# A change to a kernel

A Trainium2 kernel in Tile. Each change is traced through the code before it is run; then its result is given, and at the end why.

## The inputs

From the reference program:

~~~python
kernel_name = 'mk_adj_resnorm_d2_adj_768_a76b01'
~~~

The reference program's inputs, by name, type and shape:

~~~text
x: float32 [128, 64, 768]
adj: bool [128, 64, 64]
L0_gnn_W: float32 [12, 768, 64]
L0_gnn_b: float32 [64]
L0_gnn_w_src: float32 [12, 64, 1]
L0_gnn_w_dst: float32 [12, 64, 1]
L0_gnn_H_w: float32 [768, 768]
L0_gnn_H_b: float32 [768]
L1_gnn_Wq: float32 [768, 768]
L1_gnn_bq: float32 [768]
L1_gnn_Wk: float32 [768, 768]
L1_gnn_bk: float32 [768]
L1_gnn_Wv: float32 [768, 768]
L1_gnn_bv: float32 [768]
L1_gnn_Wf: float32 [768, 768]
L1_gnn_bf: float32 [768]
~~~

## The kernel

This version passes the check below.

~~~python
import math
from contextlib import ExitStack
import concourse.bass as bass
import concourse.tile as tile
from concourse import mybir
from concourse._compat import with_exitstack
from concourse.masks import make_identity
F32 = mybir.dt.float32
U8 = mybir.dt.uint8
AF = mybir.ActivationFunctionType
ALU = mybir.AluOpType
AX = mybir.AxisListType
PSUM = bass.MemoryType.PSUM
DRAM = bass.MemoryType.DRAM
P = 128
N = 64
D = 768
KC = D // P
KH = KC // 2
HALF = D // 2
H0, E0 = 12, 64
H1, E1 = 6, 128
BANK = 512
EP = E0 + 2
LEAKY = 0.2
EPS = 1e-5
NEG = -float(2**60)
X11, X12, X21, X22, S1, S2, S3, S4 = range(8)
W11, W21, W22, T1, T2, T3, N4 = range(7)
PLACES = {X11: 0, X12: 1, X22: 2, S1: 3, S2: 4, S3: 5, S4: 6}
TURNS = (
    ("P1", 0, X11, W11),
    ("P6", 1, S2, T2),
    ("P5", 2, S1, T1),
    ("P2", 0, X12, W21),
    ("P7", 1, S3, T3),
    ("P3", 2, S4, W22),
    ("P4", 1, X22, N4),
)
class Beat:
    def __init__(self):
        self.lines = []
        self.soon = []
        self.due = None
    def start(self, line, after=0):
        self.lines.append([after, line])
    def product(self, emit, then):
        emit()
        self.tick()
        self.due = then
    def tick(self):
        due, self.due = self.due, None
        soon, self.soon = self.soon, []
        if due:
            due()
        for work in soon:
            work()
        for line in list(self.lines):
            if line[0] > 0:
                line[0] -= 1
                continue
            wait = next(line[1], None)
            if wait is None:
                self.lines.remove(line)
            else:
                line[0] = wait - 1
    def until(self, there):
        while not there():
            self.tick()
    def drain(self):
        while self.due or self.soon or self.lines:
            self.tick()
@with_exitstack
def two_layers(
    ctx: ExitStack,
    tc: tile.TileContext,
    x: bass.AP,
    xT: bass.AP,
    adj: bass.AP,
    w0: bass.AP,
    b0: bass.AP,
    w_src: bass.AP,
    w_dst: bass.AP,
    h_w: bass.AP,
    h_b: bass.AP,
    wq: bass.AP,
    bq: bass.AP,
    wk: bass.AP,
    bk: bass.AP,
    wv: bass.AP,
    bv: bass.AP,
    wf: bass.AP,
    bf: bass.AP,
    out: bass.AP,
):
    nc = tc.nc
    n_tiles = x.shape[0] // P
    n_quads = n_tiles // 4
    n_pairs = n_tiles // 2
    beat = Beat()
    const = ctx.enter_context(tc.tile_pool(name="const", bufs=1))
    wpool = ctx.enter_context(tc.tile_pool(name="weights", bufs=3))
    dram = ctx.enter_context(tc.tile_pool(name="dram", bufs=1, space=DRAM))
    dense = ctx.enter_context(tc.tile_pool(name="dense", bufs=4, space=PSUM))
    tiny = ctx.enter_context(tc.tile_pool(name="tiny", bufs=3))
    def sb(pool, shape, tag, name, bufs=None, dtype=F32):
        return pool.tile(shape, dtype, tag=tag, name=name, bufs=bufs)
    ident = const.tile([P, P], F32, name="ident")
    make_identity(nc, ident)
    power = const.tile([P, 1], F32, name="power")
    nc.vector.memset(power, -0.5)
    three = const.tile([P, 1], F32, name="three")
    nc.vector.memset(three, 3.0)
    bv_sb = const.tile([P, KC], F32, name="bv_sb")
    bq_sb = const.tile([P, H1], F32, name="bq_sb")
    bk_sb = const.tile([P, H1], F32, name="bk_sb")
    def prepared(w, name, queue, engine):
        t = sb(wpool, [P, 7, KH, HALF], "w", name)
        blocks = w.rearrange("(k c p) (m n) -> k m p c n", k=2, p=P, m=2)
        for at, k, m in ((W11, 0, 0), (W21, 1, 0), (W22, 1, 1), (T3, 0, 1)):
            queue.dma_start(t[:, at], blocks[k, m])
        yield t
        engine.tensor_tensor(t[:, T1], t[:, T3], t[:, W11], ALU.subtract)
        yield 1
        engine.tensor_tensor(t[:, T2], t[:, W22], t[:, T1], ALU.subtract)
        yield 1
        engine.tensor_tensor(t[:, T3], t[:, W22], t[:, T3], ALU.subtract)
        engine.tensor_tensor(t[:, N4], t[:, W21], t[:, T2], ALU.subtract)
    def at_once(steps):
        t = next(steps)
        for _ in steps:
            pass
        return t
    def heads(ap, n):
        return ap.rearrange("p (h e) -> p h e", h=n)
    def over_heads(ap, n):
        return ap.unsqueeze(1).to_broadcast([P, n, ap.shape[1]])
    def per_head(ap, k):
        return ap.unsqueeze(2).to_broadcast([P, ap.shape[1], k])
    def row(w, name, pool):
        t = pool.tile([P, w.shape[0]], F32, name=name)
        nc.sync.dma_start(t, w.partition_broadcast(P))
        return t
    def sums_of_tokens(engine, s, b11, b12, b21, b22):
        engine.tensor_tensor(s[:, 0], b21, b22, ALU.add)
        engine.tensor_tensor(s[:, 1], s[:, 0], b11, ALU.subtract)
        yield 1
        engine.tensor_tensor(s[:, 2], b11, b21, ALU.subtract)
        engine.tensor_tensor(s[:, 3], b12, s[:, 1], ALU.subtract)
    def by_token(name, blocks, w, reads):
        sums = [sb(dense, [P, BANK], "dense", f"{name}{i}") for i in range(3)]
        begun = set()
        for what, to, xb, wb in TURNS:
            ps = sums[to][:, 0:HALF]
            def emit():
                for c in range(KH):
                    nc.tensor.matmul(
                        ps,
                        lhsT=blocks[xb][:, c, :],
                        rhs=w[:, wb, c, :],
                        start=(c == 0 and to not in begun),
                        stop=(c == KH - 1),
                        skip_group_check=True,
                    )
            read = reads[what]
            beat.product(emit, lambda read=read, ps=ps: read(ps))
            begun.add(to)
    def variance_to_scale(y, eps, name):
        stats = tiny.tile([P, 2, nc.vector.BN_STATS_DIM], F32, tag="stats", name=f"st_{name}")
        for i in range(2):
            nc.vector.bn_stats(stats[:, i, :], y[:, i * HALF : (i + 1) * HALF])
        mv = tiny.tile([P, nc.vector.BN_AGGR_DIM], F32, tag="mv", name=f"mv_{name}")
        nc.vector.bn_aggr(mv, stats.rearrange("p a b -> p (a b)"))
        rs = tiny.tile([P, 2], F32, tag="rs", name=f"rs_{name}")
        nc.vector.tensor_scalar(rs[:, 0:1], mv[:, 1:2], eps, None, ALU.add)
        nc.vector.tensor_scalar(rs[:, 1:2], mv[:, 0:1], -1.0, None, ALU.mult)
        yield rs
        nc.gpsimd.tensor_tensor(rs[:, 0:1], rs[:, 0:1], power, ALU.pow)
        nc.gpsimd.tensor_tensor(rs[:, 1:2], rs[:, 1:2], rs[:, 0:1], ALU.mult)
    x1_there = [dram.tile([P, D], F32, name=f"x1_there_{t}") for t in range(n_tiles)]
    v_there = [dram.tile([P, D], F32, name=f"v_there_{t}") for t in range(n_tiles)]
    ops_there = [dram.tile([P, 2, 7 * KH, P], F32, name=f"ops_there_{q}") for q in range(n_quads)]
    ready = {}
    def phase_a(pa, ps_a, dst_pool):
        w0_sb = at_once(prepared(w0, "w0_sb", nc.scalar, nc.vector))
        def load_xT(p):
            t = sb(pa, [P, KC, 2, P], "xT", f"xT_{p}", 1)
            nc.sync.dma_start(t, xT[:, p])
            return [t[:, 0:KH, 0], t[:, KH:KC, 0], t[:, 0:KH, 1], t[:, KH:KC, 1]]
        def x_blocks(p):
            b = load_xT(p)
            s = sb(pa, [P, 4, KH, P], "sx", f"sx_{p}", 1)
            yield 3
            yield from sums_of_tokens(nc.gpsimd, s, *b)
            blocks[p] = b + [s[:, i] for i in range(4)]
        blocks = {}
        beat.start(x_blocks(0))
        w_dst_sb = row(w_dst, "w_dst_sb", pa)
        w_src_sb = row(w_src, "w_src_sb", pa)
        b0_sb = row(b0, "b0_sb", pa)
        h_b_sb = row(h_b, "h_b_sb", pa)
        h_w_line = prepared(h_w, "h_w_sb", nc.scalar, nc.vector)
        h_w_sb = next(h_w_line)
        nc.sync.dma_start(bv_sb, bv.rearrange("(c p) -> p c", p=P))
        nc.sync.dma_start(bq_sb, bq.rearrange("(c p) -> p c", p=P))
        nc.sync.dma_start(bk_sb, bk.rearrange("(c p) -> p c", p=P))
        wv_line = prepared(wv, "wv_sb", nc.scalar, nc.vector)
        wv_sb = next(wv_line)
        beat.start(h_w_line, 4)
        beat.start(wv_line, 11)
        def tmp(name):
            return sb(pa, [P, D], "tmp", name, 8)
        def part(name):
            return sb(pa, [P, HALF], "part", name, 8)
        def tiles_of(p):
            return 4 * (p // 2) + p % 2, 4 * (p // 2) + p % 2 + 2
        def hidden(p, A, B):
            for S in (A, B):
                t = S["t"]
                S["h"] = sb(pa, [P, H0, EP], "h", f"h_{t}", 3)
                S["th"] = tmp(f"th_{t}")
                nc.gpsimd.memset(S["h"][:, :, E0 : E0 + 1], 1.0)
            u = {}
            def h_of(S, m):
                return S["h"][:, 6 * m : 6 * m + 6, 0:E0]
            def th_of(S, m):
                return heads(S["th"][:, m * HALF : (m + 1) * HALF], 6)
            def half_done(S, m):
                beat.soon.append(lambda: nc.scalar.activation(th_of(S, m), h_of(S, m), AF.Tanh))
            def p1(ps):
                u[1] = part(f"h1_{p}")
                nc.scalar.copy(u[1], ps)
            def p6(ps):
                u[2] = part(f"h2_{p}")
                nc.vector.tensor_tensor(u[2], u[1], ps, ALU.add)
            def p2(ps):
                nc.scalar.copy(h_of(A, 0), heads(ps, 6))
                nc.scalar.activation(th_of(A, 0), heads(ps, 6), AF.Tanh)
            def p5(ps):
                u[3] = part(f"h3_{p}")
                nc.vector.tensor_tensor(u[3], u[1], ps, ALU.add)
            def p7(ps):
                nc.vector.tensor_tensor(h_of(B, 1), heads(u[3], 6), heads(ps, 6), ALU.add)
                half_done(B, 1)
            def p4(ps):
                nc.vector.tensor_tensor(h_of(B, 0), heads(u[1], 6), heads(ps, 6), ALU.add)
                half_done(B, 0)
                beat.start(attend(B), 2)
            def p3(ps):
                nc.vector.tensor_tensor(h_of(A, 1), heads(u[2], 6), heads(ps, 6), ALU.add)
                half_done(A, 1)
                beat.start(attend(A), 1)
            by_token(f"h_{p}_", blocks[p], w0_sb, dict(P1=p1, P2=p2, P3=p3, P4=p4, P5=p5, P6=p6, P7=p7))
        def gate(p, A, B):
            for S in (A, B):
                t = S["t"]
                S["g"] = sb(pa, [P, D], "gate", f"g_{t}", 2)
                S["x"] = sb(pa, [P, D], "x", f"x_{t}", 2)
                nc.sync.dma_start(S["x"], x[t * P : (t + 1) * P, :])
            u = {}
            def g_of(S, m):
                return S["g"][:, m * HALF : (m + 1) * HALF]
            def done(S):
                g = S["g"]
                def steps():
                    nc.scalar.activation(g, g, AF.Tanh, scale=0.5)
                    yield 1
                    S["xg"] = tmp(f"xg_{S['t']}")
                    nc.scalar.activation(S["xg"], g, AF.Identity, bias=three, scale=-1.0)
                    yield 1
                    nc.gpsimd.tensor_tensor(S["xg"], S["xg"], S["x"], ALU.mult)
                beat.start(steps(), 0)
            def p1(ps):
                u[1] = part(f"g1_{p}")
                nc.vector.tensor_tensor(u[1], h_b_sb[:, HALF:D], ps, ALU.add)
                u[4] = part(f"g4_{p}")
                nc.vector.tensor_tensor(u[4], h_b_sb[:, 0:HALF], ps, ALU.add)
            def p6(ps):
                u[2] = part(f"g2_{p}")
                nc.vector.tensor_tensor(u[2], u[1], ps, ALU.add)
            def p2(ps):
                nc.vector.tensor_tensor(g_of(A, 0), h_b_sb[:, 0:HALF], ps, ALU.add)
            def p5(ps):
                u[3] = part(f"g3_{p}")
                nc.vector.tensor_tensor(u[3], u[1], ps, ALU.add)
            def p7(ps):
                nc.vector.tensor_tensor(g_of(B, 1), u[3], ps, ALU.add)
            def p4(ps):
                nc.vector.tensor_tensor(g_of(B, 0), u[4], ps, ALU.add)
                done(B)
            def p3(ps):
                nc.vector.tensor_tensor(g_of(A, 1), u[2], ps, ALU.add)
                done(A)
            by_token(f"g_{p}_", blocks[p], h_w_sb, dict(P1=p1, P2=p2, P3=p3, P4=p4, P5=p5, P6=p6, P7=p7))
        def value(p):
            A, B = tiles_of(p)
            u = {}
            def kept(t, m, name):
                r = part(name)
                to = v_there[t][:, m * HALF : (m + 1) * HALF]
                beat.soon.append(lambda: nc.sync.dma_start(to, r))
                return r
            def p1(ps):
                u[1] = part(f"v1_{p}")
                nc.scalar.copy(u[1], ps)
            def p6(ps):
                u[2] = part(f"v2_{p}")
                nc.vector.tensor_tensor(u[2], u[1], ps, ALU.add)
            def p2(ps):
                nc.scalar.copy(kept(A, 0, f"v11_{p}"), ps)
            def p5(ps):
                u[3] = part(f"v3_{p}")
                nc.vector.tensor_tensor(u[3], u[1], ps, ALU.add)
            def p7(ps):
                nc.vector.tensor_tensor(kept(B, 1, f"v22_{p}"), u[3], ps, ALU.add)
            def p4(ps):
                nc.vector.tensor_tensor(kept(B, 0, f"v21_{p}"), u[1], ps, ALU.add)
            def p3(ps):
                nc.vector.tensor_tensor(kept(A, 1, f"v12_{p}"), u[2], ps, ALU.add)
            by_token(f"v_{p}_", x1_blocks.pop(p), wv_sb, dict(P1=p1, P2=p2, P3=p3, P4=p4, P5=p5, P6=p6, P7=p7))
        def attend(S):
            t, h, th = S["t"], S["h"], S["th"]
            bias, src, top, low = S["aside"]
            bc = tmp(f"bc_{t}")
            nc.gpsimd.tensor_tensor(bc, th, w_dst_sb, ALU.mult)
            yield 1
            dst = tiny.tile([P, H0], F32, tag="dst", name=f"dst_{t}")
            nc.vector.tensor_reduce(dst, heads(bc, H0), AX.X, ALU.add)
            yield 1
            there = sb(dst_pool, [P, H0], "dst", f"there_{t}", 4)
            nc.sync.dma_start(there, dst)
            for b in range(2):
                rows = slice(b * N, (b + 1) * N)
                nc.sync.dma_start(
                    bc[rows, :],
                    there[rows, :].rearrange("j h -> (j h)").partition_broadcast(N),
                )
            nc.gpsimd.tensor_tensor(th, th, w_src_sb, ALU.mult)
            yield 1
            nc.vector.tensor_scalar(bias, S["a8"], 1.0, -NEG, ALU.subtract, ALU.mult)
            yield 1
            nc.vector.tensor_reduce(src, heads(th, H0), AX.X, ALU.add)
            yield 1
            d = tmp(f"d_{t}")
            dh = heads(d, H0)
            nc.vector.tensor_tensor(
                dh, bc.rearrange("p (j h) -> p h j", h=H0), over_heads(bias, H0), ALU.add
            )
            yield 1
            m = tiny.tile([P, 3, H0], F32, tag="m0", name=f"m0_{t}")
            nc.vector.tensor_reduce(m[:, 0], dh, AX.X, ALU.max)
            nc.vector.tensor_tensor(m[:, 1], m[:, 0], src, ALU.add)
            nc.vector.tensor_tensor(top, m[:, 0], src, ALU.add)
            nc.vector.scalar_tensor_tensor(m[:, 1], top, LEAKY, m[:, 1], ALU.mult, ALU.max)
            nc.vector.tensor_tensor(m[:, 2], src, m[:, 1], ALU.subtract)
            nc.vector.scalar_tensor_tensor(low, src, LEAKY, m[:, 1], ALU.mult, ALU.subtract)
            nc.gpsimd.tensor_tensor(
                h[:, :, 0:E0], h[:, :, 0:E0], over_heads(b0_sb, H0), ALU.add
            )
            yield 1
            e = tmp(f"e_{t}")
            nc.vector.scalar_tensor_tensor(heads(e, H0), dh, LEAKY, per_head(low, N), ALU.mult, ALU.add)
            def exps(first):
                for hd in range(first, first + 4):
                    nc.scalar.activation(dh[:, hd], dh[:, hd], AF.Exp, bias=m[:, 2, hd : hd + 1])
            exps(0)
            yield 1
            exps(4)
            nc.scalar.activation(e, e, AF.Exp)
            hx = sb(pa, [P, 6, EP], "hx", f"hx_{t}", 2)
            hp = h.rearrange("p (c r) e -> p r c e", r=2)
            nc.sync.dma_start(hx[0:N, :, 0 : E0 + 1], hp[N:P, 0, :, 0 : E0 + 1])
            nc.sync.dma_start(hx[N:P, :, 0 : E0 + 1], hp[0:N, 1, :, 0 : E0 + 1])
            yield 1
            exps(8)
            yield 1
            nc.vector.tensor_tensor(d, d, e, ALU.max)
            yield 2
            while held["turn"]:
                yield 1
            sT_ps = turn
            held["turn"] = True
            for c in range(KC):
                nc.tensor.transpose(sT_ps[:, c * P : (c + 1) * P], d[:, c * P : (c + 1) * P], ident)
            yield 1
            sT = tmp(f"sT_{t}")
            nc.scalar.copy(sT, sT_ps[:, 0:D])
            held["turn"] = False
            yield 1
            while held["f"]:
                yield 1
            held["f"] = True
            f_ps = sb(ps_a, [P, 2 * BANK], "f", f"f_ps_{t}", 1)
            for hd in range(H0):
                r = hd % 2
                at = r * BANK + hd // 2 * EP
                for b in range(2):
                    rows = slice(r * N, (r + 1) * N)
                    nc.tensor.matmul(
                        f_ps[b * N : (b + 1) * N, at : at + E0 + 1],
                        lhsT=sT[rows, hd // 2 * P + b * N : hd // 2 * P + (b + 1) * N],
                        rhs=(h[rows, hd, 0 : E0 + 1] if r == b else hx[rows, hd // 2, 0 : E0 + 1]),
                        start=True,
                        stop=True,
                    )
                if hd == 5:
                    yield 1
            yield 1
            f_ps = f_ps.rearrange("p (r n) -> p r n", r=2)[:, :, 0 : 6 * EP]
            f_ps = f_ps.rearrange("p r (c e) -> p r c e", c=6)
            r = tiny.tile([P, 2, 6, 1], F32, tag="r0", name=f"r0_{t}")
            nc.vector.reciprocal(r, f_ps[:, :, :, E0 : E0 + 1])
            f = sb(pa, [P, D], "y", f"f_{t}", 3)
            nc.vector.tensor_tensor(
                f.rearrange("p (c r e) -> p r c e", r=2, c=6),
                f_ps[:, :, :, 0:E0],
                r.to_broadcast([P, 2, 6, E0]),
                ALU.mult,
            )
            held["f"] = False
            e = tmp(f"elu_{t}")
            yield 1
            nc.scalar.activation(e, f, AF.Relu, scale=-1.0)
            nc.scalar.activation(e, e, AF.Exp, scale=-1.0)
            yield 1
            nc.vector.scalar_tensor_tensor(f, e, -1.0, f, ALU.add, ALU.max)
            yield 1
            nc.vector.scalar_tensor_tensor(f, S["g"], 1.0, f, ALU.add, ALU.mult)
            yield 1
            nc.vector.tensor_tensor(f, f, S["xg"], ALU.add)
            yield 1
            scale = variance_to_scale(f, 4.0 * EPS, f"0_{t}")
            rs = next(scale)
            next(scale, None)
            yield 1
            nc.scalar.activation(f, f, AF.Identity, bias=rs[:, 1:2], scale=rs[:, 0:1])
            yield 1
            nc.sync.dma_start(x1_there[t], f)
            while held["turn"]:
                yield 1
            x1T_ps = turn
            held["turn"] = True
            for c in range(KC):
                nc.tensor.transpose(x1T_ps[:, c * P : (c + 1) * P], f[:, c * P : (c + 1) * P], ident)
            yield 1
            p, side = S["p"], S["side"]
            if p not in x1_all:
                x1_all[p] = sb(pa, [P, 8, KH, P], "x1b", f"x1b_{p}", 1)
            xo = x1_all[p]
            nc.scalar.copy(
                xo[:, 2 * side : 2 * side + 2].rearrange("p k c t -> p (k c t)"), x1T_ps[:, 0:D]
            )
            held["turn"] = False
            turned[p] = turned.get(p, 0) + 1
            if turned[p] == 2:
                yield 1
                x1_blocks[p] = [xo[:, i] for i in range(8)]
                yield from sums_of_tokens(nc.gpsimd, xo[:, S1 : S4 + 1], *x1_blocks[p][0:4])
                yield 1
                there = ops_there[p // 2][:, p % 2]
                nc.sync.dma_start(there[:, 0 : 2 * KH], xo[:, 0:2].rearrange("p k c t -> p (k c) t"))
                nc.sync.dma_start(there[:, 2 * KH : 7 * KH], xo[:, 3:8].rearrange("p k c t -> p (k c) t"))
        x1_all, x1_blocks, turned = {}, {}, {}
        turn = ps_a.tile([P, 2 * BANK], F32, name="turn")
        held = {"turn": False, "f": False}
        def masks(p, A, B):
            a8 = sb(pa, [P, 2, N], "a8", f"a8_{p}", 2, U8)
            q, i = p // 2, p % 2
            nc.sync.dma_start(a8, adj[:, q, i : i + 3 : 2, :])
            for i, S in enumerate((A, B)):
                at = D + i * P
                parts = [turn[:, at : at + N]]
                parts += [turn[:, at + N + k * H0 : at + N + (k + 1) * H0] for k in range(3)]
                S["aside"], S["a8"] = parts, a8[:, i]
        for p in range(n_pairs):
            ta, tb = tiles_of(p)
            A = {"t": ta, "p": p, "side": 0}
            B = {"t": tb, "p": p, "side": 1}
            masks(p, A, B)
            beat.until(lambda: p in blocks)
            hidden(p, A, B)
            gate(p, A, B)
            blocks.pop(p)
            if p + 1 < n_pairs:
                beat.start(x_blocks(p + 1), 1)
            if p:
                beat.until(lambda: p - 1 in x1_blocks)
                value(p - 1)
        for name, w in (("wq_sb", wq), ("wk_sb", wk)):
            ready[name] = prepared(w, name, nc.scalar, nc.gpsimd)
            ready[name] = next(ready[name]), beat.start(ready[name], 6)
        beat.until(lambda: n_pairs - 1 in x1_blocks)
        value(n_pairs - 1)
        beat.drain()
    with (
        tc.tile_pool(name="pa", bufs=1) as pa,
        tc.tile_pool(name="ps_a", bufs=1, space=PSUM) as ps_a,
        tc.tile_pool(name="dst_there", bufs=1, space=DRAM) as dst_pool,
        tc.manual_schedule(),
    ):
        phase_a(pa, ps_a, dst_pool)
    def phase_b(pb, ps_b):
        wq_sb, wk_sb = ready["wq_sb"][0], ready["wk_sb"][0]
        wf_sb = at_once(prepared(wf, "wf_sb", nc.scalar, nc.gpsimd))
        bf_sb = row(bf, "bf_sb", pb)
        def last_bias():
            for m, parts in enumerate((((0, W11), (1, W21)), ((0, W11), (0, T1), (1, W22)))):
                ps = sb(dense, [P, BANK], "dense", f"bias_ps_{m}")[:, 0:HALF]
                steps = [(k * KH + c, wb, c) for k, wb in parts for c in range(KH)]
                for i, (at, wb, c) in enumerate(steps):
                    nc.tensor.matmul(
                        ps,
                        lhsT=bv_sb[:, at : at + 1].to_broadcast([P, P]),
                        rhs=wf_sb[:, wb, c, :],
                        start=(i == 0),
                        stop=(i == len(steps) - 1),
                    )
                to = bf_sb[:, m * HALF : (m + 1) * HALF]
                nc.vector.tensor_tensor(to, to, ps, ALU.add)
        def part(name):
            return sb(pb, [P, HALF], "part", name, 8)
        def load_block(q, k):
            t = sb(pb, [P, KH, 2, P], f"ops{k}", f"ops_{q}_{k}", 1)
            at = PLACES[k] * KH
            for i in range(2):
                nc.sync.dma_start(t[:, :, i, :], ops_there[q][:, i, at : at + KH, :])
            return t.rearrange("p c i t -> p c (i t)")
        def load(Q):
            q = Q["q"]
            a8 = sb(pb, [P, 4, N], "a8", f"a8b_{q}", 2, U8)
            nc.sync.dma_start(a8, adj[:, q])
            bias = sb(pb, [P, 4, N], "bias", f"biasb_{q}", 2)
            nc.vector.tensor_scalar(bias, a8, 1.0, -NEG, ALU.subtract, ALU.mult)
            Q["bias"] = bias
            Q["v"] = []
            for i in range(4):
                v = sb(pb, [P, 2, HALF], "v", f"v_{q}_{i}", 4)
                there = v_there[4 * q + i].rearrange("(b j) n -> j b n", b=2)
                for r in range(2):
                    nc.sync.dma_start(v[r * N : (r + 1) * N], there[:, :, r * HALF : (r + 1) * HALF])
                Q["v"].append(v)
        def by_feature(name, blocks, w, f, b_sb, r, then=None):
            sums = [sb(dense, [P, BANK], "dense", f"{name}{i}") for i in range(3)]
            begun = set()
            lo, hi = b_sb[:, f : f + 1], b_sb[:, f + 3 : f + 4]
            T = 2 * P
            u = {}
            def more(i, ps):
                u[i] = part(f"{name}u{i}")[:, 0:T]
                nc.vector.tensor_tensor(u[i], u[1], ps, ALU.add)
            def p1(ps):
                u[1] = part(f"{name}u1")[:, 0:T]
                nc.scalar.copy(u[1], ps)
            def p2(ps):
                nc.scalar.activation(r[:, 0, 0:T], ps, AF.Identity, bias=lo)
            def p7(ps):
                nc.vector.scalar_tensor_tensor(r[:, 1, T : 2 * T], ps, hi, u[3], ALU.add, ALU.add)
            def p4(ps):
                nc.vector.scalar_tensor_tensor(r[:, 0, T : 2 * T], ps, lo, u[1], ALU.add, ALU.add)
            def p3(ps):
                nc.vector.scalar_tensor_tensor(r[:, 1, 0:T], ps, hi, u[2], ALU.add, ALU.add)
            reads = dict(P1=p1, P2=p2, P3=p3, P4=p4, P5=lambda ps: more(3, ps), P6=lambda ps: more(2, ps), P7=p7)
            for what, to, xb, wb in TURNS:
                ps = sums[to][:, 0:T]
                def emit():
                    for c in range(KH):
                        nc.tensor.matmul(
                            ps,
                            lhsT=w[:, wb, c, f * P : (f + 1) * P],
                            rhs=blocks[xb][:, c, :],
                            start=(c == 0 and to not in begun),
                            stop=(c == KH - 1),
                            skip_group_check=True,
                        )
                read = reads[what]
                beat.product(emit, lambda read=read, ps=ps: read(ps))
                begun.add(to)
                if then:
                    then(xb)
        def slab(Q, f, qT, kT):
            q = Q["q"]
            s_ps = sb(ps_b, [P, 4, 2, N], "s", f"s_ps_{q}_{f}", 1)
            for r in range(2):
                for i in range(4):
                    for b in range(2):
                        at = slice(i * P + b * N, i * P + (b + 1) * N)
                        nc.tensor.matmul(
                            s_ps[b * N : (b + 1) * N, i, r, :],
                            lhsT=qT[:, r, at],
                            rhs=kT[:, r, at],
                            start=True,
                            stop=True,
                        )
            yield 1
            s = sb(pb, [P, 4, 2, N], "s", f"s_{q}_{f}", 2)
            s3 = s.rearrange("p i r j -> p (i r) j")
            nc.vector.tensor_tensor(
                s, s_ps, Q["bias"].unsqueeze(2).to_broadcast([P, 4, 2, N]), ALU.add
            )
            m = tiny.tile([P, 8], F32, tag="m1", name=f"m1_{q}_{f}")
            nc.vector.tensor_reduce(m, s3, AX.X, ALU.max)
            yield 1
            nc.vector.tensor_tensor(s3, s3, per_head(m, N), ALU.subtract)
            yield 1
            nc.scalar.activation(s, s, AF.Exp, scale=1.0 / math.sqrt(E1))
            yield 1
            d = tiny.tile([P, 8], F32, tag="d1", name=f"d1_{q}_{f}")
            nc.vector.tensor_reduce(d, s3, AX.X, ALU.add)
            rd = tiny.tile([P, 8], F32, tag="r1", name=f"r1_{q}_{f}")
            nc.vector.reciprocal(rd, d)
            yield 1
            nc.vector.tensor_tensor(s3, s3, per_head(rd, N), ALU.mult)
            yield 1
            sT_ps = sb(ps_b, [P, 4, P], "turned", f"sT1_ps_{q}_{f}", 1)
            for i in range(4):
                nc.tensor.transpose(sT_ps[:, i, :], s[:, i].rearrange("p r j -> p (r j)"), ident)
            yield 1
            sT = sb(pb, [P, 4, P], "sT", f"sT1_{q}_{f}", 2)
            nc.scalar.copy(sT, sT_ps)
            yield 1
            c_ps = sb(ps_b, [P, 2, 4, P], "c", f"c_ps_{q}_{f}", 1)
            for i in range(4):
                for r in range(2):
                    rows = slice(r * N, (r + 1) * N)
                    for b in range(2):
                        nc.tensor.matmul(
                            c_ps[:, r, i, b * N : (b + 1) * N],
                            lhsT=Q["v"][i][rows, b, f * E1 : (f + 1) * E1],
                            rhs=sT[rows, i, b * N : (b + 1) * N],
                            start=True,
                            stop=True,
                        )
            yield 1
            if f == 0:
                Q["c"] = [sb(pb, [P, 2, KH, 2, P], "cT", f"cT_{q}_{i}", 3) for i in range(2)]
            for i in range(2):
                to = Q["c"][i][:, :, f]
                src = c_ps.rearrange("p r (k i) t -> p r i k t", i=2)[:, :, i]
                (nc.scalar.copy if i == 0 else nc.vector.tensor_copy)(to, src)
            if f == 2:
                Q["done"] = True
                if q + 1 < n_quads:
                    load(quads[q + 1])
        def operands(Q, i):
            while not Q.get("done"):
                yield 1
            q, c = Q["q"], Q["c"][i]
            s = sb(pb, [P, 4, KH, P], "sc", f"sc_{q}_{i}", 2)
            b = [c[:, 0, :, 0], c[:, 1, :, 0], c[:, 0, :, 1], c[:, 1, :, 1]]
            yield from sums_of_tokens(nc.vector, s, *b)
            Q["ob", i] = b + [s[:, k] for k in range(4)]
        def rows_of(Q, i):
            q = Q["q"]
            for k in range(2):
                t = 4 * q + 2 * k + i
                y = sb(pb, [P, D], "y", f"y_{t}", 4)
                nc.sync.dma_start(y, x1_there[t])
                Q["y", i, k] = y
            yield 2
            for k in range(2):
                y = Q["y", i, k]
                nc.gpsimd.tensor_tensor(y, y, bf_sb, ALU.add)
                yield 1
        def output(Q, i):
            q = Q["q"]
            ya, yb = Q["y", i, 0], Q["y", i, 1]
            lo, hi = slice(0, HALF), slice(HALF, D)
            u = {}
            name = f"o_{q}_{i}_"
            def with_rows(k, of, y, m):
                def work():
                    u[k] = part(f"{name}{k}")
                    nc.gpsimd.tensor_tensor(u[k], u[of], y[:, m], ALU.add)
                beat.soon.append(work)
            def p1(ps):
                u[1] = part(f"{name}1")
                nc.scalar.copy(u[1], ps)
                with_rows(4, 1, yb, lo)
            def p6(ps):
                u[2] = part(f"{name}2")
                nc.vector.tensor_tensor(u[2], u[1], ps, ALU.add)
                with_rows(5, 2, ya, hi)
            def p2(ps):
                nc.vector.tensor_tensor(ya[:, lo], ya[:, lo], ps, ALU.add)
            def p5(ps):
                u[3] = part(f"{name}3")
                nc.vector.tensor_tensor(u[3], u[1], ps, ALU.add)
                with_rows(6, 3, yb, hi)
            def p7(ps):
                nc.vector.tensor_tensor(yb[:, hi], u[6], ps, ALU.add)
            def p4(ps):
                nc.vector.tensor_tensor(yb[:, lo], u[4], ps, ALU.add)
                beat.start(normed(yb, 4 * q + 2 + i), 0)
            def p3(ps):
                nc.vector.tensor_tensor(ya[:, hi], u[5], ps, ALU.add)
                beat.start(normed(ya, 4 * q + i), 0)
            by_token(name, Q["ob", i], wf_sb, dict(P1=p1, P2=p2, P3=p3, P4=p4, P5=p5, P6=p6, P7=p7))
        def normed(y, t):
            scale = variance_to_scale(y, EPS, f"1_{t}")
            rs = next(scale)
            yield 1
            next(scale, None)
            yield 1
            nc.scalar.activation(y, y, AF.Identity, bias=rs[:, 1:2], scale=rs[:, 0:1])
            yield 1
            nc.sync.dma_start(out[t * P : (t + 1) * P, :], y)
        blocks = {xb: load_block(0, xb) for _, _, xb, _ in TURNS}
        quads = {q: {"q": q} for q in range(n_quads)}
        Q, before = quads[0], None
        load(Q)
        last_bias()
        for q in range(n_quads + 1):
            for f in range(3):
                if q < n_quads:
                    qT = sb(pb, [P, 2, 4 * P], "qT", f"qT_{q}_{f}", 1)
                    by_feature(f"q_{q}_{f}_", blocks, wq_sb, f, bq_sb, qT)
                if f < 2 and before:
                    beat.start(operands(before, f))
                    beat.start(rows_of(before, f))
                if q < n_quads:
                    kT = sb(pb, [P, 2, 4 * P], "kT", f"kT_{q}_{f}", 1)
                    then = None
                    if f == 2 and q + 1 < n_quads:
                        then = lambda xb: blocks.update({xb: load_block(q + 1, xb)})
                    by_feature(f"k_{q}_{f}_", blocks, wk_sb, f, bk_sb, kT, then)
                    beat.start(slab(Q, f, qT, kT), 1)
                if f < 2 and before:
                    beat.until(lambda: ("ob", f) in before)
                    output(before, f)
            before, Q = Q, quads.get(q + 1)
        beat.drain()
    with (
        tc.tile_pool(name="pb", bufs=1) as pb,
        tc.tile_pool(name="ps_b", bufs=1, space=PSUM) as ps_b,
        tc.manual_schedule(),
    ):
        phase_b(pb, ps_b)
def kernel(**inputs):
    import numpy as np
    import concourse.bacc as bacc
    from concourse.bass_utils import run_bass_kernel_spmd
    def of(name, shape=None):
        a = np.asarray(inputs[name])
        return a if shape is None else a.reshape(shape)
    tokens = 128 * 64
    quads = tokens // P // 4
    arrays = {
        "x": of("x", (tokens, D)),
        "xT": of("x", (quads, 2, 2, P, KC, P)).transpose(5, 0, 2, 4, 1, 3).reshape(P, 2 * quads, KC, 2, P),
        "adj": of("adj").reshape(quads, 4, P, N).transpose(2, 0, 1, 3),
        "w0": of("L0_gnn_W").transpose(1, 0, 2).reshape(D, D),
        "b0": of("L0_gnn_b"),
        "w_src": of("L0_gnn_w_src", (D,)),
        "w_dst": of("L0_gnn_w_dst", (D,)),
        "h_w": of("L0_gnn_H_w").T,
        "h_b": of("L0_gnn_H_b"),
        "wq": of("L1_gnn_Wq"),
        "bq": of("L1_gnn_bq"),
        "wk": of("L1_gnn_Wk"),
        "bk": of("L1_gnn_bk"),
        "wv": of("L1_gnn_Wv"),
        "bv": of("L1_gnn_bv"),
        "wf": of("L1_gnn_Wf"),
        "bf": of("L1_gnn_bf"),
    }
    arrays = {f"in_{k}": np.ascontiguousarray(v) for k, v in arrays.items()}
    nc = bacc.Bacc("TRN2", target_bir_lowering=False, num_devices=1)
    args = [
        nc.dram_tensor(k, v.shape, mybir.dt.from_np(v.dtype), kind="ExternalInput").ap()
        for k, v in arrays.items()
    ]
    args.append(nc.dram_tensor("out", (tokens, D), F32, kind="ExternalOutput").ap())
    with tile.TileContext(nc) as tc:
        two_layers(tc, *args)
    r = run_bass_kernel_spmd(nc, [arrays], core_ids=[0])
    return r.results[0]["out"].reshape(128, N, D)
~~~

## The check

Each version is built for the chip and then run in the instruction-level simulator with its race detector on. The run must end, and the outputs must be finite and agree with the reference within bounds. A version can fail by a data race, a semaphore race, a deadlock, NaN or inf, wrong values, a read of memory that it has not written, or a refusal by the build. The simulator fills memory that was never written with NaN and refuses most reads of bytes that still belong to an earlier tile. Tile gives a tile its slot at its first write; tiles of one tag take their slots in the order in which the code first writes them, while other ready work may be reordered; a deadlock over slots is found when the kernel is built.

## Change 1, to the kernel above

~~~diff
--- before.py
+++ after.py
@@ -141,9 +141,10 @@
         t = pool.tile([P, w.shape[0]], F32, name=name)
         nc.sync.dma_start(t, w.partition_broadcast(P))
         return t
-    def sums_of_tokens(engine, s, b11, b12, b21, b22):
-        engine.tensor_tensor(s[:, 0], b21, b22, ALU.add)
-        engine.tensor_tensor(s[:, 1], s[:, 0], b11, ALU.subtract)
+    def sums_of_tokens(engine, s, b11, b12, b21, b22, first=None):
+        first = first or engine
+        first.tensor_tensor(s[:, 0], b21, b22, ALU.add)
+        first.tensor_tensor(s[:, 1], s[:, 0], b11, ALU.subtract)
         yield 1
         engine.tensor_tensor(s[:, 2], b11, b21, ALU.subtract)
         engine.tensor_tensor(s[:, 3], b12, s[:, 1], ALU.subtract)
@@ -245,11 +246,11 @@
             def p4(ps):
                 nc.vector.tensor_tensor(h_of(B, 0), heads(u[1], 6), heads(ps, 6), ALU.add)
                 half_done(B, 0)
-                beat.start(attend(B), 2)
+                beat.start(attend(B), 1)
             def p3(ps):
                 nc.vector.tensor_tensor(h_of(A, 1), heads(u[2], 6), heads(ps, 6), ALU.add)
                 half_done(A, 1)
-                beat.start(attend(A), 1)
+                beat.start(attend(A), 0)
             by_token(f"h_{p}_", blocks[p], w0_sb, dict(P1=p1, P2=p2, P3=p3, P4=p4, P5=p5, P6=p6, P7=p7))
         def gate(p, A, B):
             for S in (A, B):
@@ -455,7 +456,9 @@
             if turned[p] == 2:
                 yield 1
                 x1_blocks[p] = [xo[:, i] for i in range(8)]
-                yield from sums_of_tokens(nc.gpsimd, xo[:, S1 : S4 + 1], *x1_blocks[p][0:4])
+                yield from sums_of_tokens(
+                    nc.gpsimd, xo[:, S1 : S4 + 1], *x1_blocks[p][0:4], first=nc.vector
+                )
                 yield 1
                 there = ops_there[p // 2][:, p % 2]
                 nc.sync.dma_start(there[:, 0 : 2 * KH], xo[:, 0:2].rearrange("p k c t -> p (k c) t"))
~~~

### Trace

1. The diff, in order.
   - `sums_of_tokens` gains `first=None`. The instructions writing `s[:, 0]` and `s[:, 1]` go to `first`, or to `engine` when it is absent.
   - In `hidden`, `p4` starts `attend(B)` with 1 instead of 2.
   - In `hidden`, `p3` starts `attend(A)` with 0 instead of 1. This moves the start of `attend`, which touches tags `tmp`, `dst` and the `turn` aside columns.
   - The x1 call passes `first=nc.vector`, so two instructions on `xo[:, S1:S4+1]` (tag `x1b`) change from GpSimd to VectorE.

2. The new parameter first. `first = first or engine` runs when the generator is first advanced. The calls in `x_blocks` and `operands` pass five positional arguments after the engine and no `first`, so they keep `nc.gpsimd` and `nc.vector`. No shape changes.

3. The x1 call: are VectorE operands legal here? `xo` is an SBUF tile `[P, 8, KH, P]` with KH = 3, so each operand is `[128, 3, 128]` F32 starting at partition 0. The Trainium skill's VectorE page ties a hang to two SBUF inputs starting in different quadrants; both inputs here start in quadrant 0. The instruction writes SBUF only. Legal.

4. Does GpSimd read `s[:, 1]` before VectorE has written it? The line `engine.tensor_tensor(s[:, 3], b12, s[:, 1], ALU.subtract)` is emitted after `yield 1`, so it follows the write in program order, and Tile derives the cross-engine wait from that read after write. The inputs `b21`, `b22`, `b11` come from `nc.scalar.copy(xo[:, 2 * side ...])`, and both sides were emitted before `turned[p] == 2`. The stores to `ops_there` come after a further `yield 1`. This hunk is ordered.

5. Next, the beat. `tick` does, in order: take `due`; take `soon` and leave an empty list; call `due()`; run the taken `soon` works; loop over `list(self.lines)`. So a work appended to `beat.soon` inside `due()` lands in the new list and runs only in the following tick. A line appended to `self.lines` inside `due()` is already there when `list(self.lines)` is taken, and with count 0 it is advanced in the same tick.

6. Side B by hand, p = 0. TURNS end with P3 then P4. `product` for P4 emits, ticks (running `p3`), then sets `due` to `p4`'s read. The next product is gate's P1, whose tick, call it T+1, runs `p4`.
   - T+1: `p4` writes `h_of(B, 0)`, `half_done(B, 0)` queues the Tanh, and `attend(B)` enters with count 1, which the line loop lowers to 0.
   - T+2: `soon` runs the Tanh on `th_of(B, 0)`, then the line loop advances `attend(B)`, which reads `th`.
   
   The other half was queued by `p7`, three turns earlier. Side B reads a complete `th`.

7. Side A by hand, p = 0. Does the first read of `th` still come after both halves are written? The first half is written directly in `p2`: `nc.scalar.activation(th_of(A, 0), heads(ps, 6), AF.Tanh)`. The second half has one writer only, the lambda in `half_done(A, 1)`, queued by `p3`.
   - Tick T (the tick of product P4): `due()` is `p3`. It writes `h_of(A, 1)`, appends the Tanh to the new `soon`, and appends `[0, attend(A)]` to `lines`.
   - Still in T: the taken `soon` list predates `p3`, so it does not hold this Tanh.
   - Still in T: the line loop finds count 0 and calls `next`. `attend` emits `nc.gpsimd.tensor_tensor(bc, th, w_dst_sb, ALU.mult)`, which reads all 768 columns of `th`.
   - Tick T+1: `soon` runs and emits the Tanh that writes columns 384 to 767.
   
   With the old count 1, tick T lowered the count to 0, and T+1 ran the Tanh before advancing `attend`. The new count swaps the order of write and read.

8. Can anything else restore the order? The region is under `tc.manual_schedule()`, and Tile builds dependencies from the traced order. The read has no earlier writer of columns 384 to 767 to wait on; the later Tanh gets a write-after-read edge, placing it after the multiply. The accesses are therefore ordered, but the wrong way round, so this is not an unordered pair.

9. What lies in those bytes at p = 0? `S["th"] = tmp(...)` uses tag `tmp` with 8 slots, and a slot is assigned at the first write. The first `tmp` writes in the program are the Tanhs of this pair: `p2` for A, then `half_done(B, 1)` after `p7`. The A tile therefore takes a slot that no `tmp` tile held before. Pool `pa` opens after `const` and `weights`, which stay open, so no earlier pool handed its space back. Columns 384 to 767 are bytes never written, filled with NaN by the simulator, and the multiply on GpSimd reads them. On later trips, such as p = 1 or the last pair, the slot is recycled and the same columns hold an earlier tile's bytes.

10. Would the read be harmless if let through? The product goes to `bc`, then `tensor_reduce(dst, heads(bc, H0), AX.X, ALU.add)`. Heads 6 to 11 of `dst` would be NaN and spread through `there`, `bc`, `d` and the softmax. The second use, `nc.gpsimd.tensor_tensor(th, th, w_src_sb, ALU.mult)`, comes two ticks after the first multiply and sees the finished `th`; only the destination scores are hit.

11. The remaining effect of the earlier start is on the aside columns. `bias`, `src`, `top` and `low` lie in `turn` from column 768 to 1023, clear of the transposes in 0:768, and Tile orders their users. Slot pressure on `tmp` shifts by one tick for both sides. Nothing there precedes step 7's read.

12. Forecast. The VectorE hunk and side B's start hold. Side A's start is faulty on every schedule, in the first pair: the multiply reads the second half of `th` before its only writer is emitted. The first thing met is a read of unwritten bytes; NaN downstream is its consequence and ranks second.

Verdict before the run: it reads memory that it has not written, or goes out of bounds (chance of passing: 3 in 100).

### Result

The version read memory that it had not written, or went out of bounds.

~~~text
RuntimeError: Attempt to read data for sbuf tensor th_0_277 (id: 23) accessed memory that's partially uninitialized
~~~

## Trying a fix

Step 7 found this fault: `th_0` in the message is side A's `th` of pair 0, which step 9 shows half unwritten; 277 and id 23 are likely only tile identifiers. A repair must emit the second Tanh before `attend(A)`; emitting it inside `p3` keeps the start of 0.

~~~diff
--- before.py
+++ after.py
@@ -250,5 +250,5 @@
             def p3(ps):
                 nc.vector.tensor_tensor(h_of(A, 1), heads(u[2], 6), heads(ps, 6), ALU.add)
-                half_done(A, 1)
+                nc.scalar.activation(th_of(A, 1), h_of(A, 1), AF.Tanh)
                 beat.start(attend(A), 0)
             by_token(f"h_{p}_", blocks[p], w0_sb, dict(P1=p1, P2=p2, P3=p3, P4=p4, P5=p5, P6=p6, P7=p7))
~~~

`p3` runs in `due()`, before the line loop, so both halves of `th` are emitted before the multiply reads them. Both sides then run one tick earlier and keep their two-tick offset. In the first pair `tmp` peaks at about six of its eight slots, and `turn` and `f` stay guarded by `held`. The remaining risk is an ordering over slots or the VectorE hunk, which the first failure could have hidden. Chance of passing: 85 in 100.

The patched version passed the check.

The run confirms that the order of Tanh and multiply was the fault and, under the simulator only since the patched version was not run on a chip, that the new order passes. The patch cures it: side A's start of 0 and the VectorE hunk stay, and it gives up only the one-tick delay of that Tanh. No run tested the VectorE hunk or side B's new count alone.

## Why change 1 failed

The rule comes from the code of `tick`: work queued in `due()` runs one tick later, while a line started there with count 0 is advanced at once. Before the change, count 1 let the `soon` works run first.

A chip would be harmed too (not run): the multiply precedes the Tanh in the emitted program, so heads 6 to 11 of the destination scores would come from leftover bytes.

The trace in hindsight. The forecast was right, and steps 7 and 9 decided it: one found the read before the write, the other the never-written bytes. Step 6 has one false count: "queued by `p7`, three turns earlier". In `TURNS` P7 is fifth and P4 seventh, so it is two; its conclusion for side B stands. Steps 7 and 12 call the Tanh the only writer of the second half, but `nc.gpsimd.tensor_tensor(th, th, w_src_sb, ALU.mult)` also writes it; that comes two ticks after the faulty read, so the conclusion stands. The result agrees with step 8, which found no unordered pair: the read was met as an uninitialized one. It does not test the VectorE hunk by itself, but the patched version keeps it and passes.

To carry over. When a change lowers the start delay of a generator in a hand-written emission order, replay the scheduler's ticks up to the generator's reads and check that each deferred write whose bytes a read needs is emitted before that read.
